# A change to a kernel

A Trainium2 kernel in raw Bass. Each change is traced through the code before it is run; then its result is given, and at the end why.

## The inputs

From the reference program:

~~~python
kernel_name = 'mk_adj_resnorm_d4_adj_r2_62e921'
~~~

The reference program's inputs, by name, type and shape:

~~~text
x: float32 [64, 128, 128]
adj: float32 [64, 128, 128]
L0_gnn_Wq: float32 [128, 128]
L0_gnn_Wk: float32 [128, 128]
L0_gnn_Wv: float32 [128, 128]
L1_gnn_W_l: float32 [128, 128]
L1_gnn_W_r: float32 [128, 128]
L1_gnn_w_attn: float32 [16]
L2_gnn_W1: float32 [256, 128]
L2_gnn_b1: float32 [128]
L2_gnn_W2: float32 [128, 128]
L2_gnn_b2: float32 [128]
L2_gnn_gamma: float32 [128]
L2_gnn_beta: float32 [128]
L3_gnn_weight: float32 [128, 128]
L3_gnn_bias: float32 [128]
~~~

## The kernel

This version passes the check below. Parts that the changes do not touch are left out, as marked.

~~~python
from contextlib import ExitStack
import concourse.bass as bass
from concourse import mybir
F32 = mybir.dt.float32
ALU = mybir.AluOpType
ACT = mybir.ActivationFunctionType
AX = mybir.AxisListType
P = 128
B = 64
HEADS = 8
HF = P // HEADS
SLOPE = 0.2
# ... lines 13 to 19 left out
TILES = 10
# ... lines 21 to 23 left out
Q = 4
# ... lines 25 to 31 left out
class Steps:
    def __init__(self, eng, sem, base=0):
        self.eng, self.sem, self.base, self.n = eng, sem, base, 0
    def add(self, instruction):
        instruction.then_inc(self.sem, 1)
        self.n += 1
    def wait(self):
        self.eng.wait_ge(self.sem, self.base + self.n)
# ... lines 40 to 44 left out
    for pos in range(4):
        step(0, pos, False)
    with eng.Fori(1, NG // 4 - 1) as K:
        for pos in range(4):
# ... lines 49 to 56 left out
def layer0(nc, e):
    c = ExitStack()
    with c:
        def sb(name, shape, dt=F32):
            return c.enter_context(nc.sbuf_tensor("a_" + name, shape, dt))
        def sem(name):
            return c.enter_context(nc.semaphore("a_" + name))
        cur, ident = e.cur, e.ident
        xin, ain, x_in = e.xin, e.ain, e.x_in
        xT = sb("xT", [P, 2, G, P])
# ... lines 67 to 77 left out
        res = sb("res", [P, G, P])
        mean = sb("mean", [P, G])
        junk = sb("junk", [P, 2, P])
        xT_mm, xT_ok, t_mm, t_ok, xv_mm, xv_ok, s_mm = (sem(k) for k in (
            "xT_mm", "xT_ok", "t_mm", "t_ok", "xv_mm", "xv_ok", "s_mm"))
        top_ok, ex_ok, pr_ok, prT_mm, prT_ok, o_mm, cen_ok, sq_ok = (sem(k) for k in (
            "top_ok", "ex_ok", "pr_ok", "prT_mm", "prT_ok", "o_mm", "cen_ok", "sq_ok"))
        res_ok, seq_f, seq_b = sem("res_ok"), sem("seq_f"), sem("seq_b")
        bX, bT, bV, bS, bP, bO = e.banks[:6]
# ... lines 87 to 220 left out
def prepare(nc, e):
    c = ExitStack()
    with c:
        def sem(name):
            return c.enter_context(nc.semaphore("p_" + name))
# ... lines 226 to 229 left out
        bank = e.banks[0]
# ... lines 231 to 260 left out
def packed_buffers(nc, c, tag, slots, row_slots):
    s = Packed()
    def sb(name, shape, dt=F32):
        return c.enter_context(nc.sbuf_tensor(tag + name, shape, dt))
    def sem(name):
        return c.enter_context(nc.semaphore(tag + name))
# ... lines 267 to 270 left out
    s.after = sb("after", [P, ECAP], BF16)
    s.SI = sb("SI", [P, 4, ECAP], F32R)
    s.SIb = sb("SIb", [P, ECAP], BF16)
    s.SJ = sb("SJ", [P, slots, ECAP], F32R)
    s.SIT = sb("SIT", [P, row_slots, TILES, P])
    s.xin = sb("xin", [P, 2, P])
    s.xT = sb("xT", [P, P])
    s.hi = sb("hi", [P, 2 * P], F32R)
    s.lo = sb("lo", [P, 2 * P], F32R)
    s.junk = sb("junk", [P, P])
    s.mean = sb("mean", [P, Q])
    s.res = sb("res", [P, Q, P])
# ... lines 283 to 293 left out
    s.xT_mm = sem("xT_mm")
    s.xT_ok = sem("xT_ok")
    s.p_mm = sem("p_mm")
    s.hi_ok = sem("hi_ok")
    s.lo_ok = sem("lo_ok")
    s.u_mm = sem("u_mm")
# ... lines 300 to 304 left out
def width(k):
    return chunk(k).stop - chunk(k).start
def tiles(k):
    return range(4 * k, min(4 * k + 4, TILES))
def every_step(eng, step, extra):
    step(0, -1, False)
    for pos in range(8):
        step(0, pos, False)
    with eng.Fori(1, B // 8 - 1) as K:
        for pos in range(8):
# ... lines 315 to 377 left out
def gather_pairs(pe, s, bank, pos, k):
    w, cs, r = width(k), chunk(k), pos % 4
# ... lines 380 to 383 left out
def residual(v, e, s, z, i):
    part = e.cur[:, bass.ds(Q * i, Q), :]
# ... lines 386 to 402 left out
def layer1_packed(nc, e):
    c = ExitStack()
    with c:
        def sb(name, shape, dt=F32):
            return c.enter_context(nc.sbuf_tensor("b_" + name, shape, dt))
        def sem(name):
            return c.enter_context(nc.semaphore("b_" + name))
# ... lines 410 to 431 left out
        z_ok = sem("z_ok")
# ... lines 433 to 438 left out
        o_mm = sem("o_mm")
        os_ok = sem("os_ok")
        seq_c = sem("seq_c")
        ring = e.banks[0:3]
        bU = e.banks[3:5]
# ... lines 444 to 446 left out
        def summed(n, inner):
            return inner or LAG <= n < B + LAG
# ... lines 449 to 458 left out
        def batches(K, pos):
            return 8 // Q * K + pos // Q
# ... lines 461 to 464 left out
        def pair_bank(pos, k):
            return bU[(pos + k) % 2]
        with nc.Block() as block:
# ... lines 468 to 502 left out
            def _(pe):
# ... lines 504 to 508 left out
                def step(K, pos, inner):
# ... lines 510 to 527 left out
                    if transposed(n, pos, inner):
                        pe.wait_ge(ex_ok, batches(K, pos))
# ... lines 530 to 540 left out
                    if S:
# ... lines 542 to 544 left out
                        for k in range(CHUNKS):
                            if k == 2 and transposed(n, pos, inner):
                                pe.wait_ge(at_ok, batches(K, pos))
# ... lines 548 to 551 left out
                    if A:
                        if pos % Q == 0 and (inner or n > 0):
                            pe.wait_ge(es_ok, batches(K, pos))
                        score(0)
                    if N:
# ... lines 557 to 559 left out
                        pe.transpose(pair_bank(pos, 1)[:, 0:P], s.xin[:, (pos + 1) % 2, :], e.ident[:, :]).then_inc(s.xT_mm, 1)
                    if A:
                        gather(2)
                    if N:
                        pe.wait_ge(s.c_ok, g + 1)
                        pe.wait_ge(s.si_ok, g + 1)
                        for k in range(CHUNKS):
                            if S:
                                pe.wait_ge(w_ok, 3 * m + k + 1)
                            elif k == 2 and transposed(n, pos, inner):
                                pe.wait_ge(at_ok, batches(K, pos))
# ... lines 571 to 573 left out
                    if N:
                        pe.wait_ge(s.xT_ok, g + 1)
                        pe.matmul(pair_bank(pos, 1)[:, 0:2 * P], s.xT[:, :], e.WlrT[:, :, :], start=True, stop=True).then_inc(s.p_mm, 1)
                    if A:
                        score(2)
                    if S:
# ... lines 580 to 586 left out
                        d.then_inc(o_mm, 1)
# ... lines 588 to 598 left out
            def _(act):
                normalise_x(act, e, s, 0, 0, False)
                start_rows(act, e, s, 0, 0, False)
                def step(K, pos, inner):
# ... lines 603 to 607 left out
                    def slope(k):
                        act.wait_ge(s.u_mm, 3 * n + k + 1)
                        if inner or 3 * n + k >= 2:
                            act.wait_ge(e_mm, 3 * n + k - 1)
                        act.mul(vv[:, (pos + k) % 2, 0:width(k)], pair_bank(pos, k)[:, 0:width(k)], SLOPE).then_inc(t_ok, 1)
                    if A:
                        slope(0)
                    if transposed(n, pos, inner):
                        act.wait_ge(at_mm, i)
                        act.copy(aT[:, (pos // Q + 1) % 2, :, :],
                                 ring[2][:, 0:TILES * H].rearrange("p (j c) -> p j c", c=H)).then_inc(at_ok, 1)
                    if A:
                        slope(1)
                    if maximised(n, pos, inner):
                        act.wait_ge(e_mm, 3 * n)
                        if inner or n > Q:
                            act.wait_ge(z_ok, i - 1)
                        act.copy(es[:, :], bE[0:2 * H, 0:ECAP]).then_inc(es_ok, 1)
                    if S:
                        q = (pos - LAG) % Q
                        act.wait_ge(at_ok, softmaxes(K, pos))
                        if inner or m >= 2:
                            act.wait_ge(o_mm, m - 1)
                        act.copy(wt[:, (pos - LAG) % 2, :, P:W],
                                 aT[:, parity(pos), :, HEADS * q:HEADS * (q + 1)]).then_inc(wa_ok, 1)
                    if N:
                        shorten_rows(act, s, K, pos + 1, inner or g >= 1)
                        act.wait_ge(s.xT_mm, g + 1)
                        act.copy(s.xT[:, :], pair_bank(pos, 1)[:, 0:P]).then_inc(s.xT_ok, 1)
# ... lines 637 to 640 left out
                    if N:
                        act.wait_ge(s.p_mm, g + 1)
                        if inner or g >= 1:
                            act.wait_ge(s.u_mm, 3 * g)
                        act.copy(s.hi[:, :], pair_bank(pos, 1)[:, 0:2 * P]).then_inc(s.hi_ok, 1)
                        if inner or g >= 8:
                            act.wait_ge(g_mm, 3 * g - 21)
                        act.copy(grs[:, (pos + 1) % 8, :], pair_bank(pos, 1)[:, P:2 * P]).then_inc(s.hi_ok, 1)
                    if N2:
                        normalise_x(act, e, s, K, pos + 2, inner or n >= 0)
                    if softened(n, pos, inner):
                        act.wait_ge(z_ok, i)
# ... lines 653 to 655 left out
                    if S:
                        act.wait_ge(o_mm, m + 1)
                        if (pos - LAG) % Q == 0 and (inner or m >= 2 * Q):
                            act.wait_ge(s.cen_ok, i - 2)
                        act.copy(os[:, parity(pos), (pos - LAG) % Q, :], ring[0][:, 0:W]).then_inc(os_ok, 1)
                    if N:
                        if inner or g >= 8:
                            act.wait_ge(o_mm, g - 7)
# ... lines 664 to 668 left out
            def _(v):
                number_rows(v, e, s, 0, 0, False)
                select_rows(v, e, s, 0, 0, False)
                def step(K, pos, inner):
# ... lines 673 to 677 left out
                    def bend(k):
                        v.wait_ge(t_ok, 3 * n + k + 1)
                        w, b = width(k), (pos + k) % 2
                        v.tensor_tensor(vv[:, b, 0:w], bU[b][:, 0:w], vv[:, b, 0:w], ALU.max).then_inc(v_ok, 1)
# ... lines 682 to 689 left out
                    if S:
                        v.wait_ge(at_ok, softmaxes(K, pos))
                        if inner or m >= 2:
                            v.wait_ge(o_mm, m - 1)
                        for k in range(CHUNKS):
                            r = len(tiles(k))
                            v.wait_ge(g_mm, 3 * m + k + 1)
                            att = aT[:, parity(pos), 4 * k:4 * k + r, HEADS * q:HEADS * (q + 1)]
                            v.tensor_tensor(wt[:, b, 4 * k:4 * k + r, 0:P].rearrange("p r (h f) -> p r h f", h=HEADS),
                                            ring[k][:, 0:P * r].rearrange("p (r h f) -> p r h f", r=r, h=HEADS),
                                            att.unsqueeze(3).broadcast_to([P, r, HEADS, HF]), ALU.mult).then_inc(w_ok, 1)
                    if finished(n, pos, inner):
                        part = os[:, (pos // Q) % 2, :, :]
                        f = Steps(v, seq_c, 7 * (i - 2))
                        v.wait_ge(os_ok, n - LAG)
                        f.add(v.reciprocal(rden[:, :, :], part[:, :, P:W]))
                        f.wait()
                        f.add(v.tensor_tensor(s.res[:, :, :].rearrange("p q (h f) -> p q h f", h=HEADS),
                                              part[:, :, 0:P].rearrange("p q (h f) -> p q h f", h=HEADS),
                                              rden[:, :, :].unsqueeze(3).broadcast_to([P, Q, HEADS, HF]), ALU.mult))
                        f.wait()
                        f.add(v.scalar_tensor_tensor(s.res[:, :, :], s.res[:, :, :], SLOPE, s.res[:, :, :], ALU.mult, ALU.max))
                    if centred(n, pos, inner):
                        f = Steps(v, seq_c, 7 * (i - 2))
# ... lines 714 to 717 left out
                    if softened(n, pos, inner):
                        z.wait()
                        v.tensor_tensor(top[:, :], es[0:H, :], top[:, :], ALU.subtract).then_inc(z_ok, 1)
                    if maximised(n, pos, inner):
                        v.wait_ge(es_ok, i)
                        v.wait_ge(pad_ok, 2)
                        z.add(v.tensor_tensor(mark[:, 1:ECAP], es[H:2 * H, 1:ECAP], es[H:2 * H, 0:ECAP - 1], ALU.subtract))
# ... lines 725 to 731 left out
                    if N:
# ... lines 733 to 736 left out
                        split_low(v, s, pair_bank(pos, 1), K, pos + 1, inner or g >= 1, 2)
# ... lines 738 to 746 left out
def layer2_packed(nc, e):
    c = ExitStack()
    with c:
        def sb(name, shape, dt=F32):
            return c.enter_context(nc.sbuf_tensor("c_" + name, shape, dt))
        def sem(name):
            return c.enter_context(nc.semaphore("c_" + name))
# ... lines 754 to 760 stand in the diff
        lo = sb("lo", [P, 2, 2 * P], F32R)
        s.junk = sb("junk", [P, P])
        s.mean = sb("mean", [P, Q])
        s.res = sb("res", [P, Q, P])
        h = sb("h", [P, CHUNKS, CHUNK])
# ... lines 766 to 771 stand in the diff
        sit_in = [sem(f"sit_in{b}") for b in range(4)]
        s.x_ok = sem("x_ok")
        s.xT_mm = sem("xT_mm")
        xT_ok = sem("xT_ok")
        p_mm = sem("p_mm")
        hi_ok = sem("hi_ok")
        lo_ok = sem("lo_ok")
        s.u_mm = sem("u_mm")
        s.cen_ok = sem("cen_ok")
        s.sq_ok = sem("sq_ok")
        h_ok = sem("h_ok")
        y_mm = sem("y_mm")
        ysq_ok = sem("ysq_ok")
        sum_ok = sem("sum_ok")
# ... lines 786 to 798 stand in the diff
            return inner or 1 <= n <= B
        def part(n, pos, inner, k):
            return pos % Q == k % Q and (inner or Q + k <= n <= B + k)
        def batches(K, pos):
            return 8 // Q * K + pos // Q
        def rounds(K, pos):
            return 16 * (2 * K + pos // 4 + 1)
        with nc.Block() as block:
            @block.sync
            def _(sp):
                def step(K, pos, inner):
                    n = 8 * K + pos
                    if inner or 0 <= n < B:
                        if inner or n >= 4:
                            sp.wait_ge(s.u_mm, 3 * n - 9)
                        sp.dma_start(s.SJ[:, pos % 4, :].bitcast(F32), e.sj_v[:, n, :]).then_inc(sj_in[pos % 4], 16)
                        sp.dma_start(s.SI[:, pos % 4, :].bitcast(F32), e.si_v[:, n, :]).then_inc(si_in[pos % 4], 16)
                    m = n - 1
# ... lines 817 to 823 stand in the diff
            def _(pool):
                pool.memset(s.junk[:, :], 0.0).then_inc(s.sq_ok, 1)
            @block.tensor
            def _(pe):
                def step(K, pos, inner):
                    n = 8 * K + pos
                    g = n + 1
                    A, N, S = gathered(n, inner), gathered(n + 1, inner), summed(n, inner)
                    def gather(k):
                        w, cs, r, b = width(k), chunk(k), pos % 4, pos % 2
                        if inner or n >= 1:
                            pe.wait_ge(h_ok, 3 * n + k - 2)
                        pe.matmul(bU[k][:, 0:w], hi[:, b, 0:P], s.SJ[:, r, cs], start=True, stop=False)
                        pe.matmul(bU[k][:, 0:w], lo[:, b, 0:P], s.SJ[:, r, cs], start=False, stop=False)
                        pe.matmul(bU[k][:, 0:w], hi[:, b, P:2 * P], s.SI[:, r, cs], start=False, stop=False)
                        pe.matmul(bU[k][:, 0:w], lo[:, b, P:2 * P], s.SI[:, r, cs], start=False, stop=True).then_inc(s.u_mm, 1)
                    def mlp(k):
                        pe.wait_ge(h_ok, 3 * n + k + 1)
                        if inner or n >= 1:
                            pe.wait_ge(z_ok, 3 * n + k - 2)
                        last = tiles(k).stop - 1
                        pe.matmul(bY[k][:, 0:width(k)], e.ones3[:, :], e.b2x[:, 0:width(k)], start=True, stop=False)
                        for j in tiles(k):
                            a = P * (j - 4 * k)
                            d = pe.matmul(bY[k][:, a:a + P], h[:, k, a:a + P], e.W2c[:, :], start=False, stop=(j == last))
# ... lines 849 to 852 left out
                        pe.wait_ge(si_in[pos % 4], rounds(K, pos))
                        gather(0)
                        gather(1)
                    if N:
# ... lines 857 to 863 stand in the diff
                        mlp(1)
                    if N:
# ... lines 866 to 880 stand in the diff
                        mlp(2)
                every_step(pe, step, 7)
            @block.scalar
            def _(act):
                normalise_x(act, e, s, 0, 0, False)
                def step(K, pos, inner):
                    n = 8 * K + pos
                    g = n + 1
                    A, N, N2 = gathered(n, inner), gathered(n + 1, inner), gathered(n + 2, inner)
                    def rectify(k):
                        act.wait_ge(s.u_mm, 3 * n + k + 1)
                        if inner or n >= 1:
                            act.wait_ge(y_mm, 3 * n + k - 2)
                        act.activation(h[:, k, 0:width(k)], bU[k][:, 0:width(k)], ACT.Relu,
                                       bias=e.b1c[:, 0:1]).then_inc(h_ok, 1)
                    def square(k):
                        act.wait_ge(y_mm, 3 * n + k + 1)
                        if inner or n >= 1:
                            act.wait_ge(sum_ok, 3 * n + k - 2)
                        act.activation(ysq[:, k, 0:width(k)], bY[k][:, 0:width(k)], ACT.Square).then_inc(ysq_ok, 1)
                    def root(k):
# ... lines 902 to 915 stand in the diff
                        root(0)
                        square(1)
                    if N:
# ... lines 919 to 927 stand in the diff
                        squares(act, e, s, batches(K, pos) - 2, range(Q // 2, Q))
                    if N2:
                        normalise_x(act, e, s, K, pos + 2, inner or n >= 0)
# ... lines 931 to 936 stand in the diff
                def step(K, pos, inner):
                    n = 8 * K + pos
                    g = n + 1
                    A, N, N2 = gathered(n, inner), gathered(n + 1, inner), gathered(n + 2, inner)
                    def total(k):
                        r = len(tiles(k))
                        v.wait_ge(ysq_ok, 3 * n + k + 1)
                        if inner or n >= 1:
                            v.wait_ge(z_ok, 3 * n + k - 2)
                        v.tensor_reduce(var[:, k, 0:r], ysq[:, k, 0:width(k)].rearrange("p (j f) -> p j f", f=P),
                                        AX.X, ALU.add).then_inc(sum_ok, 1)
                    def scale(k):
                        r = len(tiles(k))
                        v.wait_ge(root_ok, 3 * n + k + 1)
                        v.reciprocal(var[:, k, 0:r], var[:, k, 0:r]).then_inc(inv_ok, 1)
# ... lines 952 to 983 stand in the diff
                        total(1)
                    if N:
# ... lines 986 to 992 stand in the diff
                    if part(n, pos, inner, 1):
                        q.add(v.tensor_tensor(bb[:, :, :], e.bet[:, :].unsqueeze(1).broadcast_to([P, Q, P]),
                                              e.deg[:, 0, bass.ds(Q * i, Q)].unsqueeze(2).broadcast_to([P, Q, P]), ALU.mult))
                    if part(n, pos, inner, 2):
                        q.add(v.tensor_tensor(own(), own(), e.rstd[:, bass.ds(Q * i, Q)].unsqueeze(2).broadcast_to([P, Q, P]),
                                              ALU.mult))
                    if part(n, pos, inner, 3):
                        q.wait()
                        q.add(v.tensor_reduce(s.mean[:, :], s.res[:, :, :], AX.X, ALU.add))
                    if part(n, pos, inner, 4):
                        q.wait()
                        v.tensor_tensor(own(), s.res[:, :, :], s.mean[:, :].unsqueeze(2).broadcast_to([P, Q, P]),
# ... lines 1005 to 1010 stand in the diff
    pass
def dense_masks(nc, c, e):
    m = Masks()
    def sb(name, shape):
        return c.enter_context(nc.sbuf_tensor("m_" + name, shape, F32))
# ... lines 1016 to 1023 left out
    banks = e.banks
    with nc.Block() as block:
# ... lines 1026 to 1039 left out
        def _(pe):
            pe.transpose(banks[1][0:HEADS, 0:P], e.hsel[:, :], e.ident[:, :]).then_inc(heads_mm, 1)
            pe.wait_ge(made, 2)
            pe.matmul(banks[2][:, 0:P], rep8[:, :], hselT[:, :], start=True, stop=True).then_inc(diag_mm, 1)
        @block.vector
        def _(v):
            v.wait_ge(masks, 3)
            v.tensor_scalar(m.Wpad[:, P - HEADS:P], e.hsel[:, :], e.wcol[:, 0:1], None, ALU.mult)
            v.tensor_copy(rep8[:, :].rearrange("k (r h) -> k r h", h=HEADS),
                          e.ident[0:HEADS, 0:HEADS].unsqueeze(1).broadcast_to([HEADS, RT, HEADS])).then_inc(made, 1)
            v.wait_ge(heads_mm, 1)
            v.tensor_copy(hselT[:, :], banks[1][0:HEADS, 0:P]).then_inc(made, 1)
            v.wait_ge(diag_mm, 1)
            v.tensor_copy(m.diag[:, :], banks[2][:, 0:P]).then_inc(diag_ok, 1)
            v.wait_ge(diag_ok, 1)
    return m
def layer1_dense(nc, e):
    c = ExitStack()
    with c:
        def sb(name, shape, dt=F32):
            return c.enter_context(nc.sbuf_tensor("gb_" + name, shape, dt))
        def sem(name):
            return c.enter_context(nc.semaphore("gb_" + name))
        cur, ident = e.cur, e.ident
        ain = sb("ain", [P, P])
        xin = sb("xin", [P, P])
        xT = sb("xT", [P, P])
# ... lines 1067 to 1078 left out
        res = sb("res", [P, P])
        mean = sb("mean", [P, 1])
        junk = sb("junk", [P, P])
        (a_in, x_ok, xT_mm, xT_ok, g_mm, gT_ok, lk_ok, lk_used, e_mm, rep_mm, arep_ok, top_ok, ex_ok, a_ok, aT_mm, aT_ok,
         o_mm, od_ok, out_mm, cen_ok, sq_ok, seq_g, seq_s, seq_t) = (sem(k) for k in (
# ... lines 1084 to 1086 left out
        bX, bG, bE, bR, bT, bO, bZ = e.banks[:7]
        masks = dense_masks(nc, c, e)
        NS = P // RS
        with nc.Block() as block:
# ... lines 1091 to 1097 left out
            def _(pe):
                with pe.Fori(0, B) as n:
                    pe.wait_ge(x_ok, n + 1)
                    pe.transpose(bX[:, 0:P], xin[:, :], ident[:, :]).then_inc(xT_mm, 1)
                    pe.wait_ge(xT_ok, n + 1)
                    pe.matmul(bG[:, 0:P], e.WlrT[:, 0, :], xT[:, :], start=True, stop=True)
                    pe.matmul(bG[:, P:2 * P], e.WlrT[:, 1, :], xT[:, :], start=True, stop=True)
                    pe.matmul(bG[:, 2 * P:3 * P], xT[:, :], e.WlrT[:, 1, :], start=True, stop=True).then_inc(g_mm, 1)
                    pe.wait_ge(a_in, 16 * n + 16)
                    pe.wait_ge(gT_ok, n + 1)
                    for t in range(NRT):
# ... lines 1109 to 1120 left out
                        pe.transpose(bT[:, 0:P], ex[:, :], ident[:, :]).then_inc(aT_mm, 1)
                        pe.wait_ge(aT_ok, m + 1)
                        pe.matmul(bO[:, 0:P], aT[:, :], gr[:, :], start=True, stop=True).then_inc(o_mm, 1)
# ... lines 1124 to 1126 left out
            def _(act):
                with act.Fori(0, B) as n:
                    act.wait_ge(xT_mm, n + 1)
                    act.copy(xT[:, :], bX[:, 0:P]).then_inc(xT_ok, 1)
                    act.wait_ge(g_mm, n + 1)
                    act.copy(gT[:, :, :], bG[:, 0:2 * P].rearrange("p (a f) -> p a f", a=2)).then_inc(gT_ok, 1)
                    act.copy(gr[:, :], bG[:, 2 * P:3 * P]).then_inc(seq_g, 1)
                    act.wait_ge(seq_g, n + 1)
                    for t in range(NRT):
# ... lines 1136 to 1139 left out
                        act.copy(aT[:, :], bT[:, 0:P]).then_inc(aT_ok, 1)
# ... lines 1141 to 1144 left out
            def _(v):
                with v.Fori(0, B) as n:
                    v.tensor_copy(xin[:, :], cur[:, n, :]).then_inc(x_ok, 1)
                    v.wait_ge(gT_ok, n + 1)
                    v.wait_ge(seq_g, n + 1)
                    for t in range(NRT):
# ... lines 1151 to 1181 left out
                        v.wait_ge(o_mm, m + 1)
                        v.tensor_tensor(od[:, :], bO[:, 0:P], masks.diag[:, :], ALU.mult).then_inc(od_ok, 1)
# ... lines 1184 to 1195 left out
                    v.tensor_scalar(cur[:, n, :], res[:, :], mean[:, 0:1], None, ALU.subtract).then_inc(cen_ok, 1)
                    v.wait_ge(cen_ok, n + 1)
def layer2_dense(nc, e):
    c = ExitStack()
    with c:
        def sb(name, shape, dt=F32):
            return c.enter_context(nc.sbuf_tensor("gc_" + name, shape, dt))
        def sem(name):
            return c.enter_context(nc.semaphore("gc_" + name))
        cur, ident = e.cur, e.ident
        ain = sb("ain", [P, P])
        aT = sb("aT", [P, P])
        xin = sb("xin", [P, P])
        xT = sb("xT", [P, P])
# ... lines 1210 to 1217 left out
        res = sb("res", [P, P])
        mean = sb("mean", [P, 1])
        junk = sb("junk", [P, P])
        (a_in, x_ok, xT_mm, xT_ok, g_mm, h1_ok, h_ok, y_mm, y_ok, ysq_ok, var_ok, cf_root, cf_ok, aT_ok, z_mm, zT_ok,
         zt_mm, cen_ok, sq_ok, seq_c, seq_x) = (sem(k) for k in (
# ... lines 1223 to 1225 left out
        bY = (bY0, bY1)
        NS = P // RS
        with nc.Block() as block:
# ... lines 1229 to 1235 left out
            def _(pe):
                with pe.Fori(0, B) as n:
# ... lines 1238 to 1240 left out
                    pe.transpose(bX[:, P:2 * P], ain[:, :], ident[:, :]).then_inc(xT_mm, 1)
                    pe.wait_ge(xT_ok, n + 1)
                    pe.matmul(bG[:, 0:P], e.W1s[:, 1, :], xT[:, :], start=True, stop=True)
                    pe.matmul(bG[:, P:2 * P], e.W1s[:, 0, :], xT[:, :], start=True, stop=True).then_inc(g_mm, 1)
                    for k in range(NS):
                        s = NS * n + k
                        pe.wait_ge(h_ok, s + 1)
# ... lines 1248 to 1327 left out
def layer3(nc, e):
    c = ExitStack()
    with c:
        def sb(name, shape, dt=F32):
            return c.enter_context(nc.sbuf_tensor("d_" + name, shape, dt))
        def sem(name):
            return c.enter_context(nc.semaphore("d_" + name))
        cur, ident = e.cur, e.ident
# ... lines 1336 to 1341 left out
        res = sb("res", [P, G, P])
# ... lines 1343 to 1347 left out
        norm_ok, sum_ok, root_ok, xd_ok, aT_mm, aT_ok, g_mm, g_ok, o_mm, cen_ok, sq_ok = (
# ... lines 1349 to 1352 left out
        bA, bG, bO = e.banks[:3]
        with nc.Block() as block:
# ... lines 1355 to 1373 left out
            def _(pe):
                def step(K, pos, inner):
                    n = 4 * K + pos
                    f, h = n + 2, n + 1
                    if group(n, inner):
# ... lines 1379 to 1383 left out
                        m.then_inc(o_mm, 1)
# ... lines 1385 to 1403 left out
            def _(act):
                def step(K, pos, inner):
# ... lines 1406 to 1411 left out
                    if group(h, inner):
                        act.wait_ge(g_mm, h + 1)
                        if inner or h >= 2:
                            act.wait_ge(o_mm, h - 1)
                        act.copy(gT[:, (pos + 1) % 2, :, :], grp(bG)).then_inc(g_ok, 1)
# ... lines 1417 to 1423 left out
                    if group(f, inner):
# ... lines 1425 to 1427 left out
                        act.copy(aT[:, pos % 2, :, :], grp(bA)).then_inc(aT_ok, 1)
# ... lines 1429 to 1440 left out
            def _(v):
                def step(K, pos, inner):
# ... lines 1443 to 1455 left out
                    if group(n, inner):
                        v.wait_ge(o_mm, n + 1)
# ... lines 1458 to 1464 left out
                    if group(f, inner):
# ... lines 1466 to 1474 left out
                        v.tensor_tensor(xd[:, pos % 2, :, :], cur[:, bass.ds(f * G, G), :],
                                        dg[:, fb, :].unsqueeze(2).broadcast_to([P, G, P]), ALU.mult).then_inc(xd_ok, 1)
                    if group(n, inner):
# ... lines 1478 to 1484 left out
                        v.tensor_tensor(cur[:, bass.ds(n * G, G), :], res[:, :, :],
                                        mean[:, :].unsqueeze(2).broadcast_to([P, G, P]), ALU.subtract).then_inc(cen_ok, 1)
                    if group(n - 1, inner):
                        inverse = scale[:, (pos - 1) % 2, :]
                        part = cur[:, bass.ds((n - 1) * G, G), :]
# ... lines 1490 to 1492 left out
                        v.tensor_tensor(part, part, inverse.unsqueeze(2).broadcast_to([P, G, P]), ALU.mult).then_inc(scaled, 1)
                every_group(v, step, 1)
def roots(nc, e, tag):
    c = ExitStack()
    with c:
        root_ok, rstd_ok = (c.enter_context(nc.semaphore(tag + k)) for k in ("root_ok", "rstd_ok"))
# ... lines 1499 to 1517 left out
def normalise(nc, e, tag):
    c = ExitStack()
    with c:
        root_ok, rstd_ok, scaled = (c.enter_context(nc.semaphore(tag + k)) for k in ("root_ok", "rstd_ok", "scaled"))
        with nc.Block() as block:
# ... lines 1523 to 1527 left out
            def _(v):
# ... lines 1529 to 1531 left out
                with v.Fori(0, NG) as n:
                    part = e.cur[:, bass.ds(n * G, G), :]
                    v.tensor_tensor(part, part, e.rstd[:, bass.ds(n * G, G)].unsqueeze(2).broadcast_to([P, G, P]),
# ... lines 1535 to 1544 left out
def adjacency_stack(nc, x, adj, Wq, Wk, Wv, W_l, W_r, w_attn, W1, b1, W2, b2, gamma, beta,
                    weight, bias, out):
    ctx = ExitStack()
    with ctx:
        def sb(name, shape, dt=F32):
            return ctx.enter_context(nc.sbuf_tensor(name, shape, dt))
        def pb(name, shape, dt=F32):
            return ctx.enter_context(nc.psum_tensor(name, shape, dt))
        def sem(name):
            return ctx.enter_context(nc.semaphore(name))
# ... lines 1555 to 1561 left out
        ident = sb("ident", [P, P])
# ... lines 1563 to 1565 left out
        W1s = sb("W1s", [P, 2, P])
# ... lines 1567 to 1569 left out
        gam = sb("gam", [P, P])
# ... lines 1571 to 1579 left out
        ones3 = sb("ones3", [P, P], BF16)
        b2x = sb("b2x", [P, CHUNK], BF16)
        number1 = sb("number1", [P, ECAP])
        deg = sb("deg", [P, 2, B])
        first = sb("first", [P, B])
# ... lines 1585 to 1591 stand in the diff
        e.x_v = x_v
        e.adj_v = adj_v
        e.out_v = out_v
        e.sj_v = nc.dram_tensor("sj_d", [B, P, ECAP], F32, kind="Internal").ap().rearrange("b p e -> p b e")
        e.sit_v = nc.dram_tensor("sit_d", [B, P, ECAP], F32, kind="Internal").ap().rearrange("b p e -> p b e")
        e.si_v = nc.dram_tensor("si_d", [B, P, ECAP], F32, kind="Internal").ap().rearrange("b p e -> p b e")
        staged = ctx.enter_context(ExitStack())
        e.xin = staged.enter_context(nc.sbuf_tensor("xin", [P, 4, G, P], F32))
        e.ain = staged.enter_context(nc.sbuf_tensor("ain", [P, 4, G, P], F32))
        e.x_in = [sem(f"x_in{b}") for b in range(4)]
        with ExitStack() as c0:
# ... lines 1603 to 1615 left out
            with nc.Block() as block:
                @block.sync
                def _(sp):
                    for k, w in enumerate((Wq, Wk, Wv, W_l, W_r)):
                        sp.dma_start(raw[:, k, :], w).then_inc(weights_in, 16)
                    sp.dma_start(W1s[:, 0, :], W1[P:2 * P, :]).then_inc(weights_in, 16)
                    sp.dma_start(W1s[:, 1, :], W1[0:P, :]).then_inc(weights_in, 16)
                    sp.dma_start(W2c[:, :], W2).then_inc(weights_in, 16)
                    sp.dma_start(W3[:, :], weight).then_inc(weights_in, 16)
                    for dst, v in ((b2r, b2), (gam, gamma), (bet, beta), (bia, bias)):
# ... lines 1626 to 1636 left out
                def _(pool):
                    for t, v in ((ident, 0.0), (eps, EPS)):
# ... lines 1639 to 1649 left out
                    pool.affine_select(out=ident[:, :], in_=ident[:, :], compare_op=ALU.not_equal, fill=1.0,
# ... lines 1651 to 1657 left out
                def _(pe):
# ... lines 1659 to 1663 left out
                    pe.transpose(banks[0][:, 3 * P:4 * P], raw[:, 4, :], ident[:, :]).then_inc(w_ready, 1)
                @block.vector
                def _(v):
# ... lines 1667 to 1672 left out
                    v.tensor_copy(identb[:, :], ident[:, :])
                    v.tensor_copy(WlrT[:, :, :], banks[0][:, 2 * P:4 * P].rearrange("p (a f) -> p a f", a=2))
# ... lines 1675 to 1682 left out
                    for k in range(Q):
                        q.add(v.tensor_scalar(put_w[:, k, HEADS * k:HEADS * (k + 1)], hsel[:, :], wcol[:, 0:1], None, ALU.mult))
                        q.add(v.tensor_copy(put_m[:, k, H + HEADS * k:H + HEADS * (k + 1)], mk[:, :].broadcast_to([P, HEADS])))
# ... lines 1686 to 1695 left out
                    q.add(v.tensor_tensor(bp[:, 0, :], b2c[:, :], bh[:, 0, :], ALU.subtract))
# ... lines 1697 to 1699 left out
                    q.add(v.tensor_tensor(bp[:, 1, :], bp[:, 0, :], bh[:, 1, :], ALU.subtract))
# ... lines 1701 to 1703 left out
                    q.add(v.tensor_scalar(pick[:, 0, :], bh[0:3, 0, :], ident[0:3, 0:1], None, ALU.mult))
                    q.wait()
                    for k in (1, 2):
                        q.add(v.scalar_tensor_tensor(pick[:, k, :], bh[0:3, k, :], ident[0:3, k:k + 1], pick[:, k - 1, :],
                                                     ALU.mult, ALU.add))
                        q.wait()
                    q.add(v.tensor_copy(b2x[0:3, :].rearrange("p (r f) -> p r f", f=P),
                                        pick[:, 2, :].unsqueeze(1).broadcast_to([3, CHUNK // P, P])))
# ... lines 1712 to 1716 left out
        e.ident = ident
        e.M = M
        e.WvT = WvT
        e.W1s = W1s
# ... lines 1721 to 1723 left out
        e.gam = gam
# ... lines 1725 to 1735 left out
        e.number1 = number1
        e.deg = deg
        e.first = first
        e.unfirst = unfirst
        e.identb = identb
# ... lines 1741 to 1746 stand in the diff
        prepare(nc, e)
        flag = nc.values_load(general[0:1, 0:1], min_val=0, max_val=1)
        before = nc.snapshot_sems()
        with nc.If(flag > 0):
            middle_general(nc, e)
# ... lines 1752 to 1789 left out
~~~

## The check

Each version is built for the chip and then run in the instruction-level simulator with its race detector on. The run must end, and the outputs must be finite and agree with the reference within bounds. A version can fail by a data race, a semaphore race, a deadlock, NaN or inf, wrong values, a read of memory that it has not written, or a refusal by the build. The simulator fills memory that was never written with NaN and refuses most reads of bytes that still belong to an earlier tile. The race detector takes semaphore waits and drains, with what follows from them, as order. Queue order serves between TensorE's matmuls and transposes, except in the row-tile case below; on another engine it does not order a compute instruction's write after an earlier compute instruction's read, whatever the distance. It also counts as data races, when nothing orders them, two engines on one PSUM bank and 32-partition quadrant, reads included; two matmuls from different row tiles of one tiling mode into one bank and quadrant; and two Pool instructions in which different Q7 cores both read or both write the same 16 partitions, the cores being counted from each operand's start partition. A wait on an engine's compute instruction covers its earlier compute instructions. Most reads of SBUF or PSUM bytes last written under another tensor's name are refused, padding included.

## Change 1, to the kernel above

~~~diff
--- before.py
+++ after.py
@@ -754,7 +754,7 @@
         s = Packed()
         s.SI = sb("SI", [P, 4, ECAP], F32R)
         s.SJ = sb("SJ", [P, 4, ECAP], F32R)
-        s.SIT = sb("SIT", [P, 4, TILES, P])
+        s.SIT = sb("SIT", [P, 4, TILES, P], F32R)
         s.xin = sb("xin", [P, 2, P])
         xT = sb("xT", [P, P])
         hi = sb("hi", [P, 2, 2 * P], F32R)
@@ -766,6 +766,8 @@
         ysq = sb("ysq", [P, CHUNKS, CHUNK])
         var = sb("var", [P, CHUNKS, 4])
         z = sb("z", [P, 2, TILES, P])
+        zz = sb("zz", [P, 2, TILES, 2 * P], F32R)
+        rest = sb("rest", [P, Q, P])
         bb = sb("bb", [P, Q, P])
         sj_in = [sem(f"sj_in{b}") for b in range(4)]
         si_in = [sem(f"si_in{b}") for b in range(4)]
@@ -786,13 +788,17 @@
         root_ok = sem("root_ok")
         inv_ok = sem("inv_ok")
         z_ok = sem("z_ok")
+        zh_ok = sem("zh_ok")
+        zl_ok = sem("zl_ok")
+        rest_ok = sem("rest_ok")
         o_mm = sem("o_mm")
         o_read = sem("o_read")
         seq_c = sem("seq_c")
         bU = e.banks[0:3]
-        bP = e.banks[3]
-        bO = e.banks[4]
         bY = e.banks[5:8]
+        bP = bU[2][:, 2 * P:4 * P]
+        bT = bY[2][:, 2 * P:3 * P]
+        bO = e.duo[:, :].rearrange("p (q a f) -> p q a f", q=Q, f=P)
         def gathered(n, inner):
             return inner or 0 <= n < B
         def summed(n, inner):
@@ -817,7 +823,7 @@
                     if inner or 0 <= m < B:
                         if inner or m >= 4:
                             sp.wait_ge(o_mm, m - 3)
-                        sp.dma_start(s.SIT[:, (pos - 1) % 4, :, :],
+                        sp.dma_start(s.SIT[:, (pos - 1) % 4, :, :].bitcast(F32),
                                      e.sit_v[:, m, :].rearrange("p (j i) -> p j i", i=P)).then_inc(sit_in[(pos - 1) % 4], 16)
                 every_step(sp, step, 1)
             @block.gpsimd
@@ -857,7 +863,7 @@
                         pe.wait_ge(s.x_ok, g + 1)
                         if inner or g >= 1:
                             pe.wait_ge(xT_ok, g)
-                        pe.transpose(bP[:, 0:P], s.xin[:, (pos + 1) % 2, :], e.ident[:, :]).then_inc(s.xT_mm, 1)
+                        pe.transpose(bT[:, :], s.xin[:, (pos + 1) % 2, :], e.ident[:, :]).then_inc(s.xT_mm, 1)
                     if A:
                         mlp(0)
                         gather(2)
@@ -866,15 +872,16 @@
                         pe.wait_ge(xT_ok, g + 1)
                         if inner or g >= 1:
                             pe.wait_ge(lo_ok, g)
-                        pe.matmul(bP[:, P:3 * P], xT[:, :], e.W1s[:, :, :], start=True, stop=True).then_inc(p_mm, 1)
+                        pe.matmul(bP[:, :], xT[:, :], e.W1s[:, :, :], start=True, stop=True).then_inc(p_mm, 1)
                     if S:
-                        m, a = n - 1, P * ((pos - 1) % Q)
-                        pe.wait_ge(z_ok, 3 * n)
+                        m = n - 1
+                        pe.wait_ge(zh_ok, 3 * n)
+                        pe.wait_ge(zl_ok, 3 * n)
                         pe.wait_ge(sit_in[(pos - 1) % 4], 16 * (2 * K + (pos - 1) // 4 + 1))
                         if (pos - 1) % Q == 0 and (inner or m >= Q):
                             pe.wait_ge(o_read, batches(K, pos))
                         for j in range(TILES):
-                            d = pe.matmul(bO[:, a:a + P], s.SIT[:, (pos - 1) % 4, j, :], z[:, (pos - 1) % 2, j, :],
+                            d = pe.matmul(bO[:, (pos - 1) % Q, :, :], s.SIT[:, (pos - 1) % 4, j, :], zz[:, (pos - 1) % 2, j, :],
                                           start=(j == 0), stop=(j == TILES - 1))
                         d.then_inc(o_mm, 1)
                     if A:
@@ -902,14 +909,27 @@
                         sd = var[:, k, 0:len(tiles(k))]
                         act.wait_ge(sum_ok, 3 * n + k + 1)
                         act.activation(sd, sd, ACT.Sqrt, bias=e.eps[:, 0:1], scale=1.0 / P).then_inc(root_ok, 1)
+                    def keep_high(n, b, k):
+                        act.wait_ge(z_ok, 3 * n + k + 1)
+                        if inner or n >= 2:
+                            act.wait_ge(o_mm, n - 1)
+                        act.copy(zz[:, b, tiles(k).start:tiles(k).stop, 0:P],
+                                 z[:, b, tiles(k).start:tiles(k).stop, :]).then_inc(zh_ok, 1)
+                    if part(n, pos, inner, 1):
+                        act.wait_ge(o_mm, n - 1)
+                        if inner or n > Q + 1:
+                            act.wait_ge(o_read, batches(K, pos) - 1)
+                        act.copy(rest[:, :, :], bO[:, :, 1, :]).then_inc(rest_ok, 1)
                     if A:
                         rectify(0)
                         rectify(1)
+                    if summed(n, inner):
+                        keep_high(n - 1, (pos - 1) % 2, 2)
                     if N:
                         act.wait_ge(s.xT_mm, g + 1)
                         if inner or g >= 1:
                             act.wait_ge(p_mm, g)
-                        act.copy(xT[:, :], bP[:, 0:P]).then_inc(xT_ok, 1)
+                        act.copy(xT[:, :], bT[:, :]).then_inc(xT_ok, 1)
                     if A:
                         square(0)
                         rectify(2)
@@ -919,9 +939,10 @@
                         act.wait_ge(p_mm, g + 1)
                         if inner or g >= 2:
                             act.wait_ge(s.u_mm, 3 * g - 3)
-                        act.copy(hi[:, (pos + 1) % 2, :], bP[:, P:3 * P]).then_inc(hi_ok, 1)
+                        act.copy(hi[:, (pos + 1) % 2, :], bP[:, :]).then_inc(hi_ok, 1)
                     if A:
                         root(1)
+                        keep_high(n, pos % 2, 0)
                     if part(n, pos, inner, 5):
                         squares(act, e, s, batches(K, pos) - 2, range(0, Q // 2))
                     if part(n, pos, inner, 6):
@@ -931,6 +952,7 @@
                     if A:
                         square(2)
                         root(2)
+                        keep_high(n, pos % 2, 1)
                 every_step(act, step, 7)
             @block.vector
             def _(v):
@@ -952,32 +974,42 @@
                         v.wait_ge(inv_ok, 3 * n + k + 1)
                         v.tensor_tensor(z[:, pos % 2, 4 * k:4 * k + r, :], bY[k][:, 0:width(k)].rearrange("p (j f) -> p j f", f=P),
                                         var[:, k, 0:r].unsqueeze(2).broadcast_to([P, r, P]), ALU.mult).then_inc(z_ok, 1)
+                    def keep_low(n, b, k):
+                        js = slice(tiles(k).start, tiles(k).stop)
+                        v.wait_ge(zh_ok, 3 * n + k + 1)
+                        v.tensor_tensor(zz[:, b, js, P:2 * P], z[:, b, js, :], zz[:, b, js, 0:P].bitcast(F32),
+                                        ALU.subtract).then_inc(zl_ok, 1)
                     i = batches(K, pos) - (2 if pos % Q == 0 else 1)
-                    q = Steps(v, seq_c, 6 * i)
+                    q = Steps(v, seq_c, 7 * i)
                     def own():
                         return e.cur[:, bass.ds(Q * i, Q), :]
                     if part(n, pos, inner, 1):
-                        v.wait_ge(o_mm, n - 1)
+                        v.wait_ge(rest_ok, i + 1)
                         if inner or n > Q + 1:
                             v.wait_ge(s.cen_ok, i)
-                        v.tensor_tensor(s.res[:, :, :], bO[:, :].rearrange("p (q f) -> p q f", f=P),
-                                        e.gam[:, :].unsqueeze(1).broadcast_to([P, Q, P]), ALU.mult).then_inc(o_read, 1)
+                        v.tensor_tensor(s.res[:, :, :], bO[:, :, 0, :], rest[:, :, :], ALU.add).then_inc(o_read, 1)
                     if part(n, pos, inner, 2):
                         q.n = 1
                         q.wait()
                         v.wait_ge(o_read, i + 1)
+                        q.add(v.tensor_tensor(s.res[:, :, :], s.res[:, :, :],
+                                              e.gam[:, :].unsqueeze(1).broadcast_to([P, Q, P]), ALU.mult))
+                        q.wait()
                         q.add(v.tensor_tensor(s.res[:, :, :], s.res[:, :, :], bb[:, :, :], ALU.add))
                     if part(n, pos, inner, 3):
-                        q.n = 3
+                        q.n = 4
                         q.wait()
                         q.add(v.tensor_tensor(s.res[:, :, :], s.res[:, :, :], own(), ALU.add))
                     if part(n, pos, inner, 4):
-                        q.n = 5
+                        q.n = 6
                         q.wait()
                         q.add(v.tensor_scalar(s.mean[:, :], s.mean[:, :], 1.0 / P, None, ALU.mult))
+                    if summed(n, inner):
+                        keep_low(n - 1, (pos - 1) % 2, 1)
+                        keep_low(n - 1, (pos - 1) % 2, 2)
                     if A:
                         if inner or n >= 2:
-                            v.wait_ge(o_mm, n - 1)
+                            v.wait_ge(zl_ok, 3 * n - 3)
                         total(0)
                     if A:
                         scale(0)
@@ -986,7 +1018,7 @@
                         v.wait_ge(hi_ok, g + 1)
                         if inner or g >= 2:
                             v.wait_ge(s.u_mm, 3 * g - 3)
-                        v.tensor_tensor(lo[:, (pos + 1) % 2, :], bP[:, P:3 * P], hi[:, (pos + 1) % 2, :].bitcast(F32),
+                        v.tensor_tensor(lo[:, (pos + 1) % 2, :], bP[:, :], hi[:, (pos + 1) % 2, :].bitcast(F32),
                                         ALU.subtract).then_inc(lo_ok, 1)
                     if A:
                         scale(1)
@@ -1005,6 +1037,7 @@
                                         ALU.subtract).then_inc(s.cen_ok, 1)
                     if A:
                         total(2)
+                        keep_low(n, pos % 2, 0)
                         scale(2)
                 every_step(v, step, 7)
 class Masks:
@@ -1585,7 +1618,9 @@
         unfirst = sb("unfirst", [P, B])
         end = sb("end", [P, B])
         general = sb("general", [P, 1], I32)
-        banks = [pb(f"bank{i}", [P, 512]) for i in range(5)]
+        banks = [pb(f"bank{i}", [P, 512]) for i in range(3)]
+        duo = pb("duo", [P, 2 * 512])
+        banks += [duo[:, 512 * i:512 * (i + 1)] for i in range(2)]
         wide = pb("wide", [P, 3 * 512])
         banks += [wide[:, 512 * i:512 * (i + 1)] for i in range(3)]
         e = Shared()
@@ -1741,6 +1776,7 @@
         e.end = end
         e.general = general
         e.wide = wide
+        e.duo = duo
         e.banks = banks
         layer0(nc, e)
         staged.close()
~~~

### Trace

1. The diff in order.
   - layer2_packed `s.SIT` becomes F32R.
   - New SBUF `zz` [P,2,10,256] F32R and `rest` [P,4,128].
   - New semaphores `zh_ok`, `zl_ok`, `rest_ok`.
   - `bP` moves from bank 3 to columns 256:512 of `bU[2]` (bank 2). `bT` is columns 256:384 of `bY[2]` (bank 7). `bO` becomes the two-bank `duo` (banks 3, 4) seen as [P,4,2,128].
   - The SIT DMA is bitcast. The PE transpose goes to `bT`, and the projection fills all of `bP`.
   - The S matmuls wait on `zh_ok`/`zl_ok` and stream `zz`, 256 columns wide.
   - ACT gains `keep_high` and the `rest` copy. It reads `bT` for `xT` and `bP` for `hi`.
   - DVE gains `keep_low`, 7 steps per batch in `seq_c`, `res` from `bO` + `rest`, and a `total(0)` wait on `zl_ok`.
   - The allocation becomes 3 banks + `duo` + `wide`, and `e.duo` is set.

2. Space and shapes. PSUM is 3 + 2 + 3 = 8 banks of 2 KiB, exactly the 8 there are. SBUF grows by 2\*10\*256\*4 = 20480 B and 4\*128\*4 = 2048 B. The layer's own tiles then sum to about 117 KB per partition. With `cur` (64\*128\*4 = 32768 B if it holds 64 rows of 128) and small constants, this stays far from 208 KiB. `bO[:, q, :, :]` is 256 contiguous fp32 columns: q = 0, 1 in bank 3, q = 2, 3 in bank 4. No output crosses a bank.

3. Operands. Does the S matmul mix dtypes? `s.SIT` and `zz` are both F32R, and both are written by an F32-bitcast DMA or by ACT/DVE with F32R output, as `hi` and `lo` are. `keep_low` has z in SBUF and `zz` bitcast to F32, so there is no second PSUM input. The new `res` add reads `bO` (PSUM) and `rest` (SBUF), one PSUM input. Legal.

4. The S chain. For n = 1, PE waits `zh_ok` 3 and `zl_ok` 3. ACT gives `zh_ok` 1 and 2 in step 0 (`keep_high(n, .., 0)` and `(.., 1)`), and 3 in step 1 after `rectify(1)`. DVE gives `zl_ok` 1 at the end of step 0, then 2 and 3 at the start of step 1. In each case the needed `z_ok` comes from a DVE `scale` that precedes the waiting `keep_low`. At n = 64, `summed` still holds, so the tail of tile 63 is written and `zh_ok` = `zl_ok` = 192 = 3\*64. No cycle is seen there.

5. `zz` reuse. `keep_high` of tile n waits `o_mm` n-1, that is, tile n-2, the last reader of the same half. `keep_low` follows it through `zh_ok`. `z[b]` is rewritten by `scale(0)` after `v.wait_ge(zl_ok, 3 * n - 3)`, which covers both readers of tile n-2. Closed.

6. `bO` and the batch. At n = 5, ACT waits `o_mm` 4 and copies `bO[:, :, 1, :]`. DVE waits `rest_ok` 1, adds, and gives `o_read` 1. PE at pos 5 waits `o_read` `batches` = 1 before it writes bank 3 again, so both readers are covered. Could ACT overwrite `rest` early? At n = 9 it waits `o_read` 2-1 = 1. ACT and DVE reads of the banks are ordered by `rest_ok`. For `seq_c`: `bb` 1, gamma 2, add 3, `own` 4, add 5, reduce 6, mean 7. The settings `q.n` = 1, 4, 6 and the base 7\*i agree.

7. Bank 2, shared now by `gather(2)`/`rectify(2)` and by `bP`. Is `gather(2)` of tile n ordered after the `hi` and `lo` reads of `bP` for tile n? `gather(0)` reads `lo[:, b, ...]` of tile n, so the wait for it must stand in the left-out lines before `gather(0)`. The later printed wait `lo_ok, g` with g = n+1 covers only the projection. That direction rests on an unseen line and is not counted either way.

8. The other direction: is the projection into `bP` ordered against ACT's `rectify(2)` read of `bU[2][:, 0:256]`? Take n = 0, g = 1. PE issues `gather(0)`, `gather(1)`, the transpose, `mlp(0)`, `gather(2)` (`u_mm` 3) and `mlp(1)`. It then waits `xT_ok` 2 and `lo_ok` 1, and writes columns 256:512 of bank 2 with `pe.matmul(bP[:, :], ...)`.
   - PE's `h_ok` waits up to here are `mlp(0)`: `h_ok` 1, and `mlp(1)`: `h_ok` 2. `rectify(2)` is `h_ok` 3, awaited first by `mlp(2)`, which is issued after the projection.
   - ACT order is `rectify(0)`, `rectify(1)`, `act.copy(xT[:, :], bT[:, :])` (`xT_ok` 2), `square(0)`, `rectify(2)`. The increment that PE waits for therefore comes before `rectify(2)` on ACT, and a wait covers only earlier instructions.
   - In reverse, does `rectify(2)` wait for the projection? It waits `u_mm` 3, and the preceding `square(0)` waits `y_mm` 1. `p_mm` 2 is awaited only further down, before the `hi` copy.
   
   Neither side orders the other. Columns differ, but the bank and all four quadrants are the same.

9. Do other waits close it at a middle trip, n = 20? PE before the projection holds `h_ok` 62, `z_ok` 59, `xT_ok` 22 and `lo_ok` 21. `rectify(2)` of tile 20 is `h_ok` 63. The same hole stands at each n from 0 to 62. At n = 63 there is no N, so no conflict. Before the change `bP` was bank 3, alone in its bank, and the order was not needed. The Trainium skill's PSUM page says that a TensorE write and a ScalarE read in one bank × quadrant collide even at disjoint columns, and that the hardware does not arbitrate.

10. Bank 7, `bT` against `mlp(2)`/`square(2)`/`scale(2)`. At n = 1 PE's transpose into `bT` waits `x_ok` 3 and `xT_ok` 2, after `h_ok` 1 and 2 from the gathers. ACT reads `bY[2]` in `square(2)` of tile 0 at the end of step 0, after `normalise_x` and after `xT_ok` 2. DVE's `scale(2)` read gives `z_ok` 3. PE waits for `z_ok` 3 only in its own `mlp(2)` of tile 1. The transpose is thus unordered with both reads: a second conflict. The later ACT copy of `bT` is ordered after `scale(2)` by `keep_high(n - 1, .., 2)` waiting `z_ok` 3n, and `mlp(2)` is after `xT_ok` g+1. Those two close.

11. Accumulation bits. The projection's `start=True` falls between complete groups of bank 2, and the transpose falls between complete groups of bank 7. No open group is cleared, so no wrong sum comes from this.

12. Weighing. No build refusal or cycle was found. The bank-2 conflict of step 8 exists from the first tile on any schedule that a detector working from waits would consider, and step 10 adds another from n = 1. The forecast is a PSUM bank conflict, reported as a data race.

Verdict before the run: it fails with a data race (chance of passing: 4 in 100).

### Result

The version failed with a data race.

~~~text
PsumBankConflict: PSUM bank conflict (core 0): Activation READ(bank2) and the earlier PE WRITE(bank2) both use PSUM bank 2, partitions 0-31, and nothing orders them: the earlier instruction is PE instruction #3920 and engine Activation is only synchronized with PE instructions through #3914.
Prior Instruction I-9504 :  PE Matmult wait:S[c_lo_ok]>=1 out=[dt.float32@bank2_set+256:[[512, 128], [1, 256]]] in=[dt.float32@W1s_set:[[256, 128], [1, 256]], dt.float32@c_xT_set:[[128, 128], [1, 128]]] start_tensor_calc=True stop_tensor_calc=True tile_size=(128, 128) tile_position=(0, 0)  update:S[c_p_mm]++1
Current Instruction I-10962 : ACT Activation wait:S[c_u_mm]>=3 out=[dt.float32@c_h_set+1024:[[1536, 128], [1, 256]]] in=[dt.float32@bank2_set:[[512, 128], [1, 256]], dt.float32@b1c_set:[[1, 128], [1, 1]], 1, 0] func=ActivationFunctionType.Relu  update:S[c_h_ok]++1
~~~

## Trying a fix

Step 8 found it: I-9504, waiting `c_lo_ok` 1, is the projection for g = 1; I-10962, waiting `c_u_mm` 3, is `rectify(2)` of tile 0, both in bank 2. PE must wait for `rectify(2)`. Step 10's bank-7 transpose needs the previous tile's `scale(2)`.

~~~diff
--- before.py
+++ after.py
@@ -864,4 +864,6 @@
                         if inner or g >= 1:
                             pe.wait_ge(xT_ok, g)
+                        if inner or n >= 1:
+                            pe.wait_ge(z_ok, 3 * n)
                         pe.transpose(bT[:, :], s.xin[:, (pos + 1) % 2, :], e.ident[:, :]).then_inc(s.xT_mm, 1)
                     if A:
@@ -873,4 +875,5 @@
                         if inner or g >= 1:
                             pe.wait_ge(lo_ok, g)
+                            pe.wait_ge(h_ok, 3 * g)
                         pe.matmul(bP[:, :], xT[:, :], e.W1s[:, :, :], start=True, stop=True).then_inc(p_mm, 1)
                     if S:
~~~

`h_ok` 3g is `rectify(2)` of tile n, fed by the already issued `gather(2)`. `z_ok` 3n is `scale(2)` of tile n-1, which follows `square(2)` through `sum_ok` and `root_ok`, and needs only PE work of earlier steps. So neither wait closes a cycle. The remaining risk is the likely `lo_ok` wait before `gather(0)` in left-out lines, or a fault in the new `zz` and `rest` chains hidden until now. A pass is likely. Chance of passing: 85 in 100.

The patched version passed the check.

The pass confirms that the two waits leave no conflict the check reports and close no cycle; the patched version was not run on a chip. It cures the fault: each wait names the last read it must follow. It gives up the overlap of the projection with `rectify(2)` and of the transpose with the previous tile's `scale(2)`. The bank-7 hunk was not tested alone, so its need is not proven by a run. The `lo_ok` wait before `gather(0)` remains a guess at left-out lines.

## Why change 1 failed

The rule comes from the message and the check: two engines on one bank and quadrant need an order, whatever the columns. Before the change the transpose and the projection shared bank 3 with no other work, so the waits of that version were enough: it passes the check. Its order of the transpose after the `lo` read of the tile before rests on left-out lines.

A chip is at risk too. The Trainium skill's PSUM page measured TensorE-write against ScalarE-read collisions, disjoint columns included, with an error status and mostly wrong read data, in runs where the two engines' accesses overlapped in time.

The trace in hindsight. The forecast before the run was right. Step 8 decided it, and the message confirms its case of n = 0. Step 9's values recount correctly: `h_ok` 62, `z_ok` 59, `xT_ok` 22, `lo_ok` 21.

Step 7 rested on left-out lines before `gather(0)` and said so; the patched version leaves them alone and passes. Step 10's second conflict, the transpose into `bT` in bank 7 against `square(2)` and `scale(2)`, holds in the printed code, but no run reported it. The patched version orders that transpose with `z_ok` 3n.

To carry over. When a change puts a second user into spare columns of a PSUM bank, check each access there against every access of another engine to the same bank and 32-partition quadrant, reads against reads included. A wait on an increment issued before an access on that access's engine does not cover it.
